# A change to a kernel

A Trainium2 kernel in Tile for eight cores. Each change is traced through the code before it is run; then its result is given, and at the end why.

## The inputs

From the reference program:

~~~python
kernel_name = 'mk_seq_preln_d1_jaxref_r4_847eed'
~~~

The reference program's inputs, by name, type and shape, before any split over the cores:

~~~text
L0_attn_hidden_states: bfloat16 [4, 1024, 512]
L0_attn_attn_norm_w: bfloat16 [512]
L0_attn_q_w: bfloat16 [512, 512]
L0_attn_k_w: bfloat16 [512, 512]
L0_attn_v_w: bfloat16 [512, 1024]
L0_attn_g_w: bfloat16 [512, 1024]
L0_attn_o_w: bfloat16 [1024, 512]
L0_attn_gnorm_w: bfloat16 [128]
L0_attn_mlp_norm_w: bfloat16 [512]
L0_attn_gate_w: bfloat16 [512, 2816]
L0_attn_down_w: bfloat16 [1408, 512]
L0_ffn_w_gate: bfloat16 [512, 2048]
L0_ffn_w_up: bfloat16 [512, 2048]
L0_ffn_w_down: bfloat16 [2048, 512]
~~~

## The kernel

This version passes the check below.

~~~python
import ml_dtypes
import numpy as np
from concourse import bass, mybir
from concourse.libnrt import (
    PhysicalAddress,
    get_dma_mask_from_physical,
    logical_to_physical_core_id,
)
F = mybir.ActivationFunctionType
A = mybir.AluOpType
BF = mybir.dt.bfloat16
F32 = mybir.dt.float32
U16 = mybir.dt.uint16
POOL, SP = mybir.EngineType.Pool, mybir.EngineType.SP
MANUAL = {mybir.EngineType.PE, mybir.EngineType.DVE, mybir.EngineType.Activation}
ORDERED = MANUAL | {POOL}
GROUP = [list(range(8))]
bf16 = ml_dtypes.bfloat16
D, H, DK, DV, T, INTER, FF = 512, 8, 64, 128, 512, 1408, 2048
def input_shard_spec():
    return {"L0_attn_hidden_states": (("core_a", "core_b"), "hbm", None)}
def _peer(arm, r):
    ph = logical_to_physical_core_id(
        arm.logical - arm.logical % 8 + r, arm.node_id_4, trn_type="TRN2"
    )
    return PhysicalAddress.from_phys(ph), get_dma_mask_from_physical(arm.pa.phys, ph)
def _inbound(arm, r):
    ph = logical_to_physical_core_id(
        arm.logical - arm.logical % 8 + r, arm.node_id_4, trn_type="TRN2"
    )
    return bin(get_dma_mask_from_physical(ph, arm.pa.phys)).count("1")
def _tables():
    gamma = 1.0 - 2.0 ** (-5.0 - np.arange(H))
    inv = 1.0 / 10000.0 ** (np.arange(0, DK, 2) / DK)
    p = np.arange(128)
    sgn = np.where(p % 64 < 32, -1.0, 1.0)
    rqs, rks, epss = [], [], []
    for half in range(2):
        t = np.arange(T) + T * half
        ang = t[None, :] * inv[p % 32][:, None]
        cos, sin = np.cos(ang), np.sin(ang) * sgn[:, None]
        rqs.append(np.stack([cos, sin], 1) * DK**-0.5)
        rk = np.zeros((128, 4, 2, T))
        for ft in range(4):
            g = gamma[2 * ft + p // 64][:, None] ** (T - t[None, :].astype(np.float64))
            rk[:, ft, 0] = cos * g
            rk[:, ft, 1] = sin * g
        rks.append(rk)
        ii = (np.arange(4)[None, :] * 128 + p[:, None]).astype(np.float64) + T * half
        split = gamma.reshape(4, 2).T.reshape(H)
        epss.append(1e-6 * split[None, None, :] ** (2.0 * (T - ii[:, :, None])))
    perm = np.zeros((128, 128))
    perm[p, p ^ 32] = 1.0
    caus = (p[None, :] >= p[:, None]).astype(np.float64)
    return (
        np.concatenate(rqs).reshape(256, 1024).astype(bf16),
        np.concatenate(rks).reshape(256, 4096).astype(bf16),
        np.concatenate([np.eye(128), perm, caus], 1).astype(bf16),
        np.concatenate(epss).reshape(256, 32).astype(np.float32),
    )
def kernel(tc, ins, outs):
    nc = tc.nc
    g = {k[3:]: v for k, v in ins.items()}
    x_in, out = g["attn_hidden_states"], outs[0]
    rq_np, rk_np, mats_np, eps_np = _tables()
    rq_d = nc.inline_tensor(rq_np, name="rope_q")
    rk_d = nc.inline_tensor(rk_np, name="rope_k")
    mats_d = nc.inline_tensor(mats_np, name="mats")
    eps_d = nc.inline_tensor(eps_np, name="epst")
    def load(dst, src):
        nc.sync.dma_start(out=dst, in_=src)
    def wview(name):
        return g[name].rearrange("(k p) n -> p k n", p=128)
    with (
        tc.sbuf_pool(name="keep", bufs=1) as kp,
        tc.psum_pool(name="ps", bufs=8) as pp,
    ):
        def psum(dt=F32):
            return pp.tile([128, 512 if dt == F32 else 1024], dt, name="ps", tag="ps")
        warm = kp.tile([128, T], BF, name="warm")
        nc.vector.memset(warm[:], 0.0)
        x = kp.tile([128, 4, D], BF, name="x")
        xs = x_in[0].rearrange("(t p) d -> p t d", p=128)
        mats = kp.tile([128, 384], BF, name="mats_s")
        ident, perm, caus = mats[:, 0:128], mats[:, 128:256], mats[:, 256:384]
        nwa = kp.tile([4, 128], BF, name="nwa")
        nwb = kp.tile([5, 128], BF, name="nwb")
        load(x[:, 0], xs[:, 0])
        load(x[:, 1], xs[:, 1])
        load(mats[:, 0:256], mats_d[:, 0:256])
        load(nwa[:], g["attn_attn_norm_w"].rearrange("(a p) -> a p", p=128))
        epst = kp.tile([128, 4, 8], F32, name="epst_s")
        mhalf = kp.tile([128, 16], F32, name="mhalf")
        nc.vector.memset(mhalf[:], -0.5)
        xp = kp.tile([128, 4, D], F32, name="xp")
        r = kp.tile([128, 4, D], F32, name="r")
        hmT = kp.tile([128, 4, T], BF, name="hmT")
        act = kp.tile([128, 11, T], BF, name="act")
        gate_w = kp.tile([128, 4, 2 * INTER], BF, name="gate_w")
        down_w = kp.tile([128, 11, D], BF, name="down_w")
        wn = kp.tile([128, 16], F32, name="wn")
        V = nc.vector
        ts4 = [slice(t * 128, t * 128 + 128) for t in range(4)]
        def transpose4(dst_ps, src):
            for kt in range(src.shape[-1] // 128):
                nc.tensor.transpose(dst_ps[:, ts(kt)], src[:, ts(kt)], ident)
        def rsqrt(dst, src, eps):
            nc.gpsimd.tensor_scalar(dst, src, eps, None, A.add)
            nc.gpsimd.tensor_tensor(dst, dst, mhalf[:, 0 : dst.shape[-1]], A.pow)
        def ts(i):
            return slice(i * 128, i * 128 + 128)
        def quad(ap_):
            return ap_.rearrange("p (a b) -> p a b", a=4)
        def mlp(ft, lo, hi):
            pg, pu = psum(), psum()
            n = hi - lo
            for dst, off in ((pg, 0), (pu, INTER)):
                for kt in range(4):
                    nc.tensor.matmul(
                        dst[:, 0:n], lhsT=gate_w[:, kt, off + ft * 128 : off + ft * 128 + 128],
                        rhs=hmT[:, kt, lo:hi], start=(kt == 0), stop=(kt == 3),
                    )
            sg = kp.tile([128, T], BF, name="sg", bufs=3)
            nc.scalar.activation(sg[:, 0:n], pg[:, 0:n], F.Silu)
            V.tensor_tensor(act[:, ft, lo:hi], pu[:, 0:n], sg[:, 0:n], A.mult)
        with (
            tc.sbuf_pool(name="attn", bufs=1) as ap,
            tc.manual_schedule(engines=ORDERED),
        ):
            k_w = ap.tile([128, 4, D], BF, name="k_w")
            q_w = ap.tile([128, 4, D], BF, name="q_w")
            v_w = ap.tile([128, 4, 2 * D], BF, name="v_w")
            g_w = ap.tile([128, 4, 2 * D], BF, name="g_w")
            rk = ap.tile([128, 4, 2, T], BF, name="rk")
            rq = ap.tile([128, 2, T], BF, name="rq")
            o_w = ap.tile([128, 8, D], BF, name="o_w")
            load(k_w[:], wview("attn_k_w"))
            load(v_w[:, :, 0:512], wview("attn_v_w")[:, :, 0:512])
            load(x[:, 2], xs[:, 2])
            load(x[:, 3], xs[:, 3])
            load(v_w[:, :, 512:1024], wview("attn_v_w")[:, :, 512:1024])
            load(nwb[0:4, :], g["attn_mlp_norm_w"].rearrange("(a p) -> a p", p=128))
            load(nwb[4:5, :], g["attn_gnorm_w"].rearrange("(a p) -> a p", p=128))
            rows = bass.ds((nc.sync.partition_id() % 2) * 128, 128)
            load(rk[:], rk_d[rows, :].rearrange("p (a b c) -> p a b c", a=4, b=2))
            load(q_w[:], wview("attn_q_w"))
            load(rq[:], rq_d[rows, :].rearrange("p (b c) -> p b c", b=2))
            load(mats[:, 256:384], mats_d[:, 256:384])
            load(g_w[:], wview("attn_g_w"))
            load(epst[:], eps_d[rows, :].rearrange("p (a b) -> p a b", a=4))
            load(o_w[:], wview("attn_o_w"))
            wps = psum()
            def warmup(n, cols):
                for _ in range(n):
                    nc.tensor.matmul(
                        wps[:, 0:cols], lhsT=warm[:, 0:128], rhs=warm[:, 0:cols],
                        start=True, stop=True,
                    )
            mv = ap.tile([128, 4, 2], F32, name="mv")
            sd = ap.tile([128, 4], F32, name="sd")
            rs0 = ap.tile([128, 4], F32, name="rs0")
            r1 = ap.tile([128, 4], F32, name="r1")
            nm = ap.tile([128, 4], F32, name="nm")
            hT3 = ap.tile([128, 3, T], BF, name="hT3")
            hT1 = ap.tile([128, T], BF, name="hT1")
            hT = [hT3[:, k] for k in range(3)] + [hT1[:]]
            sts, xh0 = {}, {}
            def bns(tt):
                sts[tt] = ap.tile([128, 6], F32, name="st", bufs=4)
                V.bn_stats(sts[tt][:], x[:, tt])
            def aggr(tt):
                one = slice(tt, tt + 1)
                V.bn_aggr(mv[:, tt], sts[tt][:])
                V.tensor_scalar(
                    sd[:, one], mv[:, tt, 1:2], 1.0 + 1e-6, 1e-11, A.mult, A.add
                )
                nc.scalar.activation(sd[:, one], sd[:, one], F.Sqrt)
            def normed(tt):
                one = slice(tt, tt + 1)
                V.reciprocal(rs0[:, one], sd[:, one])
                scaled(tt)
            def scaled(tt):
                xh = ap.tile([128, D], BF, name="xh", bufs=4)
                V.tensor_scalar(
                    xh[:], x[:, tt], mv[:, tt, 0:1], rs0[:, tt : tt + 1],
                    A.subtract, A.mult,
                )
                xh0[tt] = xh
            def pool_scale(tt):
                one = slice(tt, tt + 1)
                V.bn_aggr(mv[:, tt], sts[tt][:])
                nc.gpsimd.tensor_scalar(
                    sd[:, one], mv[:, tt, 1:2], 1.0 + 1e-6, 1e-11, A.mult, A.add
                )
                nc.gpsimd.tensor_tensor(rs0[:, one], sd[:, one], mhalf[:, 0:1], A.pow)
            def xtr(tt):
                pt, p1 = psum(BF), psum(BF)
                for kt in range(4):
                    dst = p1[:, 0:128] if kt == 3 else pt[:, ts(kt)]
                    nc.tensor.transpose(dst, xh0[tt][:, ts(kt)], ident)
                xh0[tt] = pt, p1
            def evac(tt):
                pt, p1 = xh0[tt]
                if tt < 2:
                    nc.scalar.activation(
                        hT1[:, ts(tt)], p1[:, 0:128], F.Copy, scale=w1[:, 3:4]
                    )
                else:
                    V.tensor_scalar(hT1[:, ts(tt)], p1[:, 0:128], w1[:, 3:4], None, A.mult)
                V.tensor_tensor(
                    hT3[:, :, ts(tt)], quad(pt[:, 0:512])[:, 0:3],
                    w1[:, 0:3].unsqueeze(2).broadcast_to([128, 3, 128]), A.mult,
                )
            kr = ap.tile([128, 4, T], BF, name="kr")
            qr = ap.tile([128, 4, T], BF, name="qr")
            v = ap.tile([128, 4, 2 * D], BF, name="v")
            gs = ap.tile([128, 4, 2 * D], BF, name="gs")
            raws = {}
            def projmm(w, ft, lo, hi):
                p1 = psum()
                for kt in range(4):
                    nc.tensor.matmul(
                        p1[:, 0 : hi - lo], lhsT=w[:, kt, ts(ft)], rhs=hT[kt][:, lo:hi],
                        start=(kt == 0), stop=(kt == 3),
                    )
                return p1
            def projraw(p1, key, lo, hi):
                if key not in raws:
                    raws[key] = ap.tile([128, T], BF, name="raw", bufs=6)
                nc.scalar.activation(raws[key][:, lo:hi], p1[:, 0 : hi - lo], F.Copy)
            def proj(w, ft, key, lo, hi):
                projraw(projmm(w, ft, lo, hi), key, lo, hi)
            def swap(key, lo=0, hi=T, copy=nc.gpsimd.tensor_copy, blocks=range(4)):
                raw = raws[key]
                if ("s", key) not in raws:
                    raws["s", key] = ap.tile([128, T], BF, name="sw", bufs=5)
                sw = raws["s", key]
                for b in blocks:
                    c = b ^ 1
                    copy(
                        sw[b * 32 : b * 32 + 32, lo:hi], raw[c * 32 : c * 32 + 32, lo:hi]
                    )
            def turn(raw, cs):
                t1 = ap.tile([128, T], BF, name="t1", bufs=6)
                V.tensor_tensor(t1[:], raw[:], cs, A.mult)
                return t1
            def krope(ft):
                key = "k", ft
                t1 = turn(raws.pop(key), rk[:, ft, 0])
                t2 = turn(raws.pop(("s", key)), rk[:, ft, 1])
                V.tensor_tensor(kr[:, ft], t1[:], t2[:], A.add)
            qts = {}
            def qcos(ft):
                qts[ft] = turn(raws.pop(("q", ft)), rq[:, 0])
            def qsin(ft):
                t1 = turn(raws.pop(("s", ("q", ft))), rq[:, 1])
                qts[ft] = qts[ft], t1
            def qadd(ft):
                t1, t2 = qts.pop(ft)
                V.tensor_tensor(qr[:, ft], t1[:], t2[:], A.add)
            def tokproj(w, dst, fn, tt, hf):
                p1 = psum()
                cols = slice(hf * 512, hf * 512 + 512)
                for kt in range(4):
                    nc.tensor.matmul(
                        p1[:], lhsT=hT[kt][:, ts(tt)], rhs=w[:, kt, cols],
                        start=(kt == 0), stop=(kt == 3),
                    )
                nc.scalar.activation(dst[:, tt, cols], p1[:], fn)
            snap = [ap.tile([128, 512], BF, name=f"snap{i}") for i in range(4)]
            recv = ap.tile([128, 512], BF, name="recv")
            nc.gpsimd.memset(recv[:], 0.0)
            kT = ap.tile([128, 4, D], BF, name="kT")
            U = []
            def state(tt):
                U.append(psum())
                for h in range(8):
                    rows = slice(h % 2 * 64, h % 2 * 64 + 64)
                    nc.tensor.matmul(
                        U[tt][rows, ts(h // 2)],
                        lhsT=kT[:, tt, h * 64 : h * 64 + 64], rhs=v[:, tt, ts(h)],
                        start=True, stop=True,
                    )
            def prefix(tt):
                if tt:
                    V.tensor_tensor(snap[tt][:], U[tt][:], snap[tt - 1][:], A.add)
                else:
                    nc.scalar.activation(snap[0][:], U[0][:], F.Copy)
            def ktrans_ft(tt):
                pt = psum(BF)
                for ft in range(4):
                    nc.tensor.transpose(pt[:, ts(ft)], kr[:, ft, ts(tt)], ident)
                if tt < 2:
                    V.tensor_copy(kT[:, tt], pt[:, 0:512])
                else:
                    nc.scalar.activation(kT[:, tt], pt[:, 0:512], F.Copy)
            def gp(i):
                tokproj(g_w, gs, F.Silu, i // 2, i % 2)
            def vp(i):
                tokproj(v_w, v, F.Copy, i // 2, i % 2)
            def kp_(ft, lo, hi):
                proj(k_w, ft, ("k", ft), lo, hi)
            def qp(ft):
                qraw(ft, qmm(ft))
            def qmm(ft):
                return projmm(q_w, ft, 0, T)
            def qraw(ft, p1):
                projraw(p1, ("q", ft), 0, T)
            def shift():
                nc.gpsimd.tensor_tensor(nm[:], mv[:, :, 0], r1[:], A.mult)
                nc.gpsimd.tensor_scalar(nm[:], nm[:], -1.0, None, A.mult)
            def base(c):
                one = slice(c, c + 1)
                nc.scalar.activation(
                    xp[:, c], x[:, c], F.Identity, scale=r1[:, one], bias=nm[:, one]
                )
            bns(0)
            aggr(0)
            warmup(8, 512)
            pw = psum(BF)
            nc.tensor.transpose(pw[:, 0:4], nwa[:], ident[0:4, 0:4])
            w1, w2, wgn = wn[:, 0:4], wn[:, 4:8], wn[:, 8:9]
            warmup(1, 128)
            normed(0)
            xtr(0)
            V.tensor_copy(w1, pw[:, 0:4])
            bns(1)
            evac(0)
            aggr(1)
            normed(1)
            warmup(1, 512)
            for ft in range(4):
                kp_(ft, 0, 128)
            with tc.collective(
                replica_groups=GROUP, shared_outs=[recv[:]], sems=1,
                alternate_barrier_sems=True,
            ) as cc:
                xtr(1)
                evac(1)
                vp(0)
                bns(2)
                pool_scale(2)
                bns(3)
                pool_scale(3)
                scaled(2)
                for ft in range(4):
                    kp_(ft, 128, 256)
                scaled(3)
                for ft in range(3):
                    swap(("k", ft), 0, 256)
                vp(2)
                nc.scalar.activation(sd[:, 2:3], sd[:, 0:1], F.Silu)
                xtr(2)
                evac(2)
                vp(1)
                xtr(3)
                pw2 = psum(BF)
                nc.tensor.transpose(pw2[:, 0:5], nwb[:], ident[0:5, 0:5])
                evac(3)
                V.tensor_copy(wn[:, 4:9], pw2[:, 0:5])
                vp(3)
                for ft in range(4):
                    kp_(ft, 256, 512)
                    if ft < 3:
                        swap(("k", ft), 256, 512)
                swap(("k", 3), copy=nc.scalar.copy)
                vp(4)
                for ft in (0, 1, 3, 2):
                    krope(ft)
                vp(5)
                qp(0)
                swap(("q", 0))
                vp(6)
                vp(7)
                qp(1)
                swap(("q", 1))
                for tt in range(4):
                    ktrans_ft(tt)
                qcos(0)
                qsin(0)
                qp(2)
                swap(("q", 2))
                for tt in range(4):
                    state(tt)
                prefix(0)
                qadd(0)
                qcos(1)
                prefix(1)
                qsin(1)
                prefix(2)
                qadd(1)
                prefix(3)
                qp(3)
                swap(("q", 3), copy=nc.scalar.copy, blocks=(0, 1))
                swap(("q", 3), blocks=(2, 3))
                qcos(2)
                qsin(2)
                qcos(3)
                qadd(2)
                qsin(3)
                qadd(3)
                for arm in tc.SwitchCoreId([POOL], n=128):
                    me = arm.logical % 8
                    if me % 2 == 0:
                        pa, mask = _peer(arm, me + 1)
                        cc.remote_dma(
                            recv[:],
                            snap[3][:],
                            remote_sem=cc.sems[0],
                            pid=pa.pnc, routing_id=pa.rid, dma_engine_mask=mask,
                        )
                    else:
                        cc.wait_entry_barrier(synchronizes=[recv[:]])
                        cc.wait_inc(
                            cc.sems[0], _inbound(arm, me - 1), acquire=[recv[:]]
                        )
            nc.gpsimd.memset(gate_w[:, 0, 0:1], 0.0)
            nc.gpsimd.memset(down_w[:, 0, 0:1], 0.0)
            load(gate_w[:], wview("attn_gate_w"))
            load(down_w[:], wview("attn_down_w"))
            Tc = [recv]
            def carry(c):
                s = ap.tile([128, 512], BF, name=f"Tc{c}")
                nc.gpsimd.tensor_tensor(s[:], snap[c - 1][:], recv[:], A.add)
                Tc.append(s)
            scs, pos, ogs = {}, {}, {}
            scp = {}
            def scores(c, fts=range(4)):
                if 0 in fts:
                    scs[c] = ap.tile([128, 2, 4, 128], BF, name="sc", bufs=4)
                    scp[c] = psum(), psum()
                for u in range(2):
                    rows = slice(u * 64, u * 64 + 64)
                    for i in fts:
                        nc.tensor.matmul(
                            scp[c][u][:, ts(i)], lhsT=kr[rows, i, ts(c)],
                            rhs=qr[rows, i, ts(c)], start=True, stop=True,
                        )
                for u in range(2 if 3 in fts else 0):
                    V.tensor_tensor(
                        scs[c][:, u], quad(scp[c][u][:]),
                        caus.unsqueeze(1).broadcast_to([128, 4, 128]), A.mult,
                    )
            def cross(c, fts=range(4)):
                if 0 in fts:
                    pos[c, 0], pos[c, 1] = psum(), psum()
                for i in fts:
                    for u in range(2):
                        rows = slice(u * 64, u * 64 + 64)
                        nc.tensor.matmul(
                            pos[c, u][:, ts(i)], lhsT=qr[rows, i, ts(c)],
                            rhs=Tc[c][rows, ts(i)],
                            start=(i == 0), stop=False, skip_group_check=True,
                        )
            def attend(c):
                sc = scs.pop(c)
                for u in range(2):
                    for i in range(4):
                        nc.tensor.matmul(
                            pos[c, u][:, ts(i)],
                            lhsT=sc[:, u, i], rhs=v[:, c, ts(2 * i + u)],
                            start=False, stop=True, skip_group_check=True,
                        )
            def squares(c, u):
                ss = ap.tile([128, 4], F32, name="ss", bufs=6)
                rs = ap.tile([128, 4], F32, name="rs", bufs=6)
                for i in range(4):
                    jk = ap.tile([128, 128], BF, name="jk", bufs=2)
                    nc.scalar.activation(
                        jk[:], pos[c, u][:, ts(i)], F.Square, scale=DV**-0.5,
                        accum_out=ss[:, i : i + 1],
                    )
                nc.gpsimd.tensor_tensor(
                    ss[:], ss[:], epst[:, c, u * 4 : u * 4 + 4], A.add
                )
                nc.gpsimd.tensor_tensor(rs[:], ss[:], mhalf[:, 0:4], A.pow)
                rss[c, u] = rs
            rss = {}
            def ogate(c, u):
                if u == 0:
                    ogs[c] = ap.tile([128, 2 * D], BF, name="og", bufs=2)
                rs, p1 = rss.pop((c, u)), pos.pop((c, u))
                for i in range(4):
                    V.scalar_tensor_tensor(
                        ogs[c][:, ts(u * 4 + i)], p1[:, ts(i)], rs[:, i : i + 1],
                        gs[:, c, ts(2 * i + u)], A.mult, A.mult,
                    )
            oTs, ops_, hms = {}, {}, {}
            def otrans(c, us=(0, 1)):
                if c not in oTs:
                    pt = psum(BF)
                    p1 = psum(BF)[:, 0:512] if c == 3 else pt[:, 512:1024]
                    oTs[c] = (pt[:, 0:512], p1), [
                        ap.tile([128, 4, 128], BF, name=f"oT{u}", bufs=3)
                        for u in range(2)
                    ]
                for u in us:
                    transpose4(oTs[c][0][u], ogs[c][:, u * 512 : u * 512 + 512])
            def half(t, u):
                return t[u][:].rearrange("p a b -> p (a b)")
            def oTa(c):
                pts, oT = oTs[c]
                nc.scalar.activation(half(oT, 0), pts[0], F.Copy, scale=wgn)
            def oTb(c):
                pts, oT = oTs[c]
                V.tensor_scalar(half(oT, 1), pts[1], wgn, None, A.mult)
            def oproj(c, us=(0, 1)):
                if 0 in us:
                    ops_[c] = psum()
                for u, i in ((u, i) for u in us for i in range(4)):
                    nc.tensor.matmul(
                        ops_[c][:], lhsT=oTs[c][1][u][:, i], rhs=o_w[:, 2 * i + u],
                        start=(u + i == 0), stop=(u == 1 and i == 3),
                    )
            def resid(c):
                V.tensor_tensor(r[:, c], ops_.pop(c)[:], xp[:, c], A.add)
            def rsq(c):
                jk2 = ap.tile([128, D], BF, name="jk2")
                s2 = ap.tile([128, 3], F32, name="s2", bufs=4)
                nc.scalar.activation(
                    jk2[:], r[:, c], F.Square, scale=D**-0.5, accum_out=s2[:, 0:1]
                )
                rsqrt(s2[:, 1:2], s2[:, 0:1], 1e-6)
                rss[c] = s2
            def hmid(c):
                hm = ap.tile([128, D], BF, name="hm", bufs=2)
                V.tensor_scalar(hm[:], r[:, c], rss.pop(c)[:, 1:2], None, A.mult)
                hms[c] = hm
            def htrans(c):
                pt = psum(BF)
                transpose4(pt, hms.pop(c))
                V.tensor_tensor(
                    hmT[:, :, ts(c)], quad(pt[:, 0:512]),
                    w2.unsqueeze(2).broadcast_to([128, 4, 128]), A.mult,
                )
                nc.gpsimd.tensor_tensor(r[:, c], r[:, c], x[:, c], A.add)
            gp(0)
            gp(1)
            gp(2)
            rsqrt(r1[:], mv[:, :, 1], 1e-5)
            shift()
            base(0)
            carry(1)
            carry(2)
            carry(3)
            for fts in ((0, 1, 2), (3,)):
                scores(0, fts)
                scores(1, fts)
                cross(0, fts)
            gp(3)
            attend(0)
            squares(0, 0)
            squares(0, 1)
            cross(1)
            scores(2)
            attend(1)
            squares(1, 0)
            squares(1, 1)
            gp(4)
            ogate(0, 0)
            gp(5)
            ogate(0, 1)
            gp(6)
            base(1)
            cross(2)
            scores(3)
            otrans(0)
            oTa(0)
            attend(2)
            squares(2, 0)
            squares(2, 1)
            ogate(1, 0)
            oTb(0)
            ogate(1, 1)
            cross(3)
            attend(3)
            squares(3, 0)
            squares(3, 1)
            ogate(2, 0)
            oproj(0)
            otrans(1)
            oTa(1)
            ogate(2, 1)
            oTb(1)
            gp(7)
            resid(0)
            otrans(2)
            oTa(2)
            oTb(2)
            rsq(0)
            ogate(3, 0)
            oproj(1)
            resid(1)
            rsq(1)
            hmid(0)
            oproj(2, [0])
            otrans(3, [0])
            oTa(3)
            base(2)
            ogate(3, 1)
            oproj(2, [1])
            hmid(1)
            otrans(3, [1])
            oTb(3)
            htrans(0)
            oproj(3, [0])
            resid(2)
            htrans(1)
            oproj(3, [1])
            rsq(2)
            base(3)
            hmid(2)
            resid(3)
            rsq(3)
            mlp(0, 0, 256)
            mlp(1, 0, 256)
            htrans(2)
            hmid(3)
            mlp(2, 0, 256)
            mlp(3, 0, 256)
            mlp(4, 0, 256)
            htrans(3)
            for ft in range(5, 11):
                mlp(ft, 0, 256)
            for ft in range(11):
                mlp(ft, 256, 512)
        with (
            tc.sbuf_pool(name="ffn", bufs=1, reuse_waits="tile") as fp,
            tc.manual_schedule(engines=MANUAL),
        ):
            parts = [(0, 0, 512), (1, 0, 512)]
            parts += [(tt, lo, lo + 256) for tt in (2, 3) for lo in (0, 256)]
            every = [
                fp.tile([128, 8, hi - lo], BF, name=f"every{i}")
                for i, (tt, lo, hi) in enumerate(parts)
            ]
            h2T = fp.tile([128, 4, T], BF, name="h2T")
            wg = fp.tile([128, 4, FF], BF, name="wg")
            wu = fp.tile([128, 4, FF], BF, name="wu")
            wd = fp.tile([128, 4, 4, D], BF, name="wd")
            load(wg[:], wview("ffn_w_gate"))
            load(wu[:], wview("ffn_w_up"))
            load(
                wd[:],
                g["ffn_w_down"].rearrange("(b p q) n -> p b q n", p=128, q=4),
            )
            xhs = {}
            def mdown(tt, *mid):
                p1 = psum()
                for ft in range(11):
                    if ft == 4:
                        for fn, arg in mid:
                            fn(arg)
                    nc.tensor.matmul(
                        p1[:], lhsT=act[:, ft, ts(tt)], rhs=down_w[:, ft],
                        start=(ft == 0), stop=(ft == 10),
                    )
                V.tensor_tensor(r[:, tt], p1[:], r[:, tt], A.add)
                st = fp.tile([128, 6], F32, name="st2", bufs=2)
                mv2 = fp.tile([128, 4], F32, name="mv2", bufs=4)
                V.bn_stats(st[:], r[:, tt])
                V.bn_aggr(mv2[:, 0:2], st[:])
                rsqrt(mv2[:, 3:4], mv2[:, 1:2], 1e-5)
                xh = fp.tile([128, D], BF, name="xh2", bufs=2)
                V.tensor_scalar(
                    xh[:], r[:, tt], mv2[:, 0:1], mv2[:, 3:4], A.subtract, A.mult
                )
                xhs[tt] = xh
            def xtrans(tt):
                pt = psum(BF)
                transpose4(pt, xhs.pop(tt))
                nc.scalar.activation(h2T[:, :, ts(tt)], quad(pt[:, 0:512]), F.Copy)
            wgv = wg[:].rearrange("p k (b n q) -> p k b q n", b=4, q=4)
            wuv = wu[:].rearrange("p k (b n q) -> p k b q n", b=4, q=4)
            hhs, hss = {}, {}
            def gateup(gb, q, lo, hi):
                n = hi - lo
                w = 256 // n
                if q == 0:
                    hhs[gb, lo] = (
                        fp.tile([128, 4, 256], BF, name="hh", bufs=3),
                        fp.tile([128, 4, 256], BF, name="a", bufs=3),
                    )
                hh, a = (t_[:, q : q + w, 0:n] for t_ in hhs[gb, lo])
                pg, pu = psum(), psum()
                for dst, wv in ((pg, wgv), (pu, wuv)):
                    for i in range(w):
                        for kt in range(4):
                            nc.tensor.matmul(
                                dst[:, i * n : i * n + n],
                                lhsT=wv[:, kt, gb, q + i], rhs=h2T[:, kt, lo:hi],
                                start=(i == 0 and kt == 0), stop=(kt == 3),
                                skip_group_check=True,
                            )
                sg = kp.tile([128, T], BF, name="sg", bufs=3)
                nc.scalar.activation(sg[:, 0:256], pg[:, 0:256], F.Silu)
                def grp(t_):
                    return t_[:, 0:256].rearrange("p (i t) -> p i t", i=w)
                def mult():
                    V.tensor_tensor(hh, grp(pu), grp(sg), A.mult)
                def mag():
                    nc.scalar.activation(a, hh, F.Abs)
                return mult, mag
            def flip(dst, src):
                nc.scalar.activation(dst, src, F.Copy, scale=-1.0, bias=1.0)
            def sparsify(gb, lo, hi, eng):
                hh, a = hhs.pop((gb, lo))
                n = hi - lo
                sl = slice(0, n)
                def tmp(name, *shape, bufs=2):
                    return fp.tile([128, *shape, 256], BF, name=name, bufs=bufs)[..., sl]
                hs = fp.tile([128, 4, 256], BF, name="hs", bufs=6)
                for tt in range(lo // 128, hi // 128):
                    hss[gb, tt] = hs[:, :, tt * 128 - lo : tt * 128 - lo + 128]
                av = a[:].rearrange("p (i j) t -> p i j t", j=2)[:, :, :, sl]
                mx, mn, g2 = tmp("mx", 2), tmp("mn", 2), tmp("g2", 2, 2)
                dd, D2 = tmp("dd", 2, bufs=1), tmp("D2", 2)
                kpm = tmp("kpm", 2, 2)
                V.tensor_tensor(mx, av[:, :, 0], av[:, :, 1], A.max)
                V.tensor_tensor(mn, av[:, :, 0], av[:, :, 1], A.min)
                V.tensor_tensor(g2[:, :, 1], av[:, :, 0], av[:, :, 1], A.is_ge)
                flip(g2[:, :, 0], g2[:, :, 1])
                yield
                V.tensor_tensor(dd[:, 0], mn[:, 0], mx[:, 1], A.is_ge)
                V.tensor_tensor(dd[:, 1], mn[:, 1], mx[:, 0], A.is_gt)
                V.tensor_tensor(D2, dd, dd[:, ::-1], A.subtract)
                yield
                V.tensor_tensor(
                    kpm, D2.unsqueeze(2).broadcast_to([128, 2, 2, n]), g2, A.is_ge
                )
                yield
                eng.tensor_tensor(
                    hs[:, :, sl], hh[:, :, sl], kpm.rearrange("p i j t -> p (i j) t"),
                    A.mult,
                )
            def sparsify_last(gb, lo, hi):
                hh, a = (t_[:, :, 0 : hi - lo] for t_ in hhs[gb, lo])
                n = hi - lo
                def tmp(name, *shape, bufs=2):
                    return fp.tile([128, *shape, 256], BF, name=name, bufs=bufs)[..., 0:n]
                hs = hss[gb, lo // 128] = tmp("hs", 4, bufs=6)
                mx, mn, g2 = tmp("mx", 2), tmp("mn", 2), tmp("g2", 2, 2)
                dd, D2 = tmp("dd", 2, bufs=1), tmp("D2", 2)
                kpm = tmp("kpm", 2, 2)
                def comp(dst, i, op):
                    V.tensor_tensor(dst, a[:, 2 * i], a[:, 2 * i + 1], op)
                def compare(i):
                    comp(mx[:, i], i, A.max)
                    comp(mn[:, i], i, A.min)
                    comp(g2[:, i, 1], i, A.is_ge)
                    flip(g2[:, i, 0], g2[:, i, 1])
                compare(0)
                yield
                V.tensor_scalar(
                    a[:, 2:4].bitcast(U16), hh[:, 2:4].bitcast(U16), 0x7FFF, None,
                    A.bitwise_and,
                )
                compare(1)
                V.tensor_tensor(dd[:, 0], mn[:, 0], mx[:, 1], A.is_ge)
                V.tensor_tensor(dd[:, 1], mn[:, 1], mx[:, 0], A.is_gt)
                V.tensor_tensor(D2, dd, dd[:, ::-1], A.subtract)
                for i in range(2):
                    V.tensor_tensor(
                        kpm[:, i], D2[:, i].unsqueeze(1).broadcast_to([128, 2, n]),
                        g2[:, i], A.is_ge,
                    )
                for i in range(2):
                    pr = slice(2 * i, 2 * i + 2)
                    V.tensor_tensor(hs[:, pr], hh[:, pr], kpm[:, i], A.mult)
            pd = {}
            def down(gb, tt, halves=((0, 512),)):
                for lo, hi in halves:
                    key = tt, lo
                    if key not in pd:
                        pd[key] = psum()
                    for q in range(4):
                        nc.tensor.matmul(
                            pd[key][:, 0 : hi - lo],
                            lhsT=hss[gb, tt][:, q], rhs=wd[:, gb, q, lo:hi],
                            start=(gb == 0 and q == 0), stop=(gb == 3 and q == 3),
                            skip_group_check=True,
                        )
            mdown(0)
            mdown(1)
            mdown(2)
            mdown(3, (xtrans, 0), (xtrans, 1))
            mags = []
            def flush():
                while mags:
                    mags.pop()()
            def unit(gb, lo, hi, sparse, after=None, dense=0, eng=V, lag=False):
                steps = iter(sparse or ())
                for q in range(0, 4, 256 // (hi - lo)):
                    mult, mag = gateup(gb, q, lo, hi)
                    if dense != 2:
                        next(steps, None)
                    mult()
                    flush()
                    mags.append(mag)
                    if dense:
                        for _ in range(dense % 2 + dense // 2 * 2):
                            next(steps, None)
                    for fn, *args in (after or {}).get(q, ()):
                        fn(*args)
                if not lag:
                    flush()
                return sparsify(gb, lo, hi, eng)
            def finish(cc, i):
                tt, lo, hi = parts[i]
                ob = every[i][:, 0]
                acc = pd[tt, lo][:, 0 : hi - lo]
                if i == 3:
                    nc.scalar.activation(ob, acc, F.Copy)
                elif i > 3:
                    V.tensor_tensor(ob, acc, r[:, tt, lo:hi], A.add)
                else:
                    raw = fp.tile([128, 512], F32, name="raw", bufs=2)[:, 0 : hi - lo]
                    nc.scalar.activation(raw, acc, F.Copy)
                    nc.gpsimd.tensor_tensor(ob, raw, r[:, tt, lo:hi], A.add)
                for arm in tc.SwitchCoreId([POOL, SP], n=128):
                    me = arm.logical % 8
                    if me:
                        pa, mask = _peer(arm, 0)
                        cc.remote_dma(
                            every[i][:, me], ob, remote_sem=cc.sems[i],
                            pid=pa.pnc, routing_id=pa.rid, dma_engine_mask=mask,
                            local_sem=cc.sems[6],
                        )
                    else:
                        if i == 0:
                            cc.wait_entry_barrier(synchronizes=[])
                        cc.wait_inc(
                            cc.sems[i], sum(_inbound(arm, q) for q in range(1, 8)),
                            acquire=[every[i][:]],
                        )
                        nc.sync.dma_start(
                            out=out.rearrange("b (s c p) d -> p (b s) c d", s=2, p=128)[
                                :, :, tt, lo:hi
                            ],
                            in_=every[i][:],
                        )
            sp = unit(0, 0, 256, None)
            for e in every:
                nc.gpsimd.memset(e[:], 0.0)
            rb = fp.tile([128, 256], BF, name="rb")
            nc.gpsimd.tensor_copy(rb[:], r[:, 2, 256:512])
            xtrans(2)
            xtrans(3)
            with tc.collective(
                replica_groups=GROUP, shared_outs=[e[:] for e in every], sems=7,
                alternate_barrier_sems=True,
            ) as cc:
                def pair(gb, tt):
                    return {1: [(down, gb, tt)], 3: [(down, gb, tt + 1)]}
                sp = unit(1, 0, 256, sp)
                sp = unit(2, 0, 256, sp, pair(0, 0))
                sp = unit(3, 0, 256, sp, pair(1, 0))
                kw = dict(dense=1)
                sp = unit(0, 256, 384, sp, {2: [(down, 2, 0)]}, **kw)
                sp = unit(1, 256, 384, sp, {2: [(down, 2, 1)]}, **kw)
                cuts = [c[1:] for c in parts[4:]]
                sp = unit(2, 256, 384, sp, {2: [(down, 3, 0)]}, **kw)
                sp = unit(3, 256, 384, sp, {0: [(finish, cc, 0)], 2: [(down, 3, 1)]}, **kw)
                sp = unit(
                    0, 384, 512, sp, {0: [(finish, cc, 1)], 2: [(down, 0, 2, cuts)]}, **kw
                )
                sp = unit(1, 384, 512, sp, {2: [(down, 1, 2, cuts)]}, **kw)
                sp = unit(
                    2, 384, 512, sp, {2: [(down, 2, 2, cuts)]}, eng=nc.gpsimd, **kw
                )
                mult, mag = gateup(3, 0, 384, 512)
                last = sparsify_last(3, 384, 512)
                next(sp)
                mult()
                mag()
                next(sp)
                next(sp)
                mult, _ = gateup(3, 2, 384, 512)
                down(3, 2, cuts)
                nc.tensor.matmul(
                    pd[2, 256][:, 0:256], lhsT=ident, rhs=rb[:],
                    start=False, stop=True, skip_group_check=True,
                )
                finish(cc, 2)
                next(sp, None)
                next(last)
                mult()
                finish(cc, 3)
                down(0, 3, cuts)
                down(1, 3, cuts)
                for _ in last:
                    pass
                for i, cut in enumerate(cuts):
                    down(2, 3, [cut])
                    down(3, 3, [cut])
                    finish(cc, 4 + i)
                for arm in tc.SwitchCoreId([POOL], n=128):
                    if arm.logical % 8:
                        _, mask = _peer(arm, 0)
                        cc.wait_inc(
                            cc.sems[6], bin(mask).count("1") * len(parts),
                            acquire_for_writing=[e[:, 0] for e in every],
                            block_collective=True,
                        )
~~~

## The check

Each version is built for the chip and then run in the instruction-level simulator with its race detector on. The run must end, and the outputs must be finite and agree with the reference within bounds. A version can fail by a data race, a semaphore race, a deadlock, NaN or inf, wrong values, a read of memory that it has not written, or a refusal by the build. The simulator fills memory that was never written with NaN and refuses most reads of bytes that still belong to an earlier tile. Tile gives a tile its slot at its first write; tiles of one tag take their slots in the order in which the code first writes them, while other ready work may be reordered; a deadlock over slots is found when the kernel is built.

## Change 1, to the kernel above

~~~diff
--- before.py
+++ after.py
@@ -85,7 +85,8 @@
         ident, perm, caus = mats[:, 0:128], mats[:, 128:256], mats[:, 256:384]
         nwa = kp.tile([4, 128], BF, name="nwa")
         nwb = kp.tile([5, 128], BF, name="nwb")
-        load(x[:, 0], xs[:, 0])
+        load(x[:, 0, 0:256], xs[:, 0, 0:256])
+        load(x[:, 0, 256:512], xs[:, 0, 256:512])
         load(x[:, 1], xs[:, 1])
         load(mats[:, 0:256], mats_d[:, 0:256])
         load(nwa[:], g["attn_attn_norm_w"].rearrange("(a p) -> a p", p=128))
@@ -157,24 +158,27 @@
                         start=True, stop=True,
                     )
             mv = ap.tile([128, 4, 2], F32, name="mv")
+            tiny = ap.tile([128, 1], F32, name="tiny")
+            V.memset(tiny[:], 1e-11)
             sd = ap.tile([128, 4], F32, name="sd")
             rs0 = ap.tile([128, 4], F32, name="rs0")
             r1 = ap.tile([128, 4], F32, name="r1")
             nm = ap.tile([128, 4], F32, name="nm")
-            hT3 = ap.tile([128, 3, T], BF, name="hT3")
-            hT1 = ap.tile([128, T], BF, name="hT1")
-            hT = [hT3[:, k] for k in range(3)] + [hT1[:]]
+            hT2 = ap.tile([128, 2, T], BF, name="hT01")
+            hTs = [ap.tile([128, T], BF, name=f"hT{k}") for k in (2, 3)]
+            hT = [hT2[:, k] for k in range(2)] + [t_[:] for t_ in hTs]
             sts, xh0 = {}, {}
             def bns(tt):
-                sts[tt] = ap.tile([128, 6], F32, name="st", bufs=4)
-                V.bn_stats(sts[tt][:], x[:, tt])
+                n = 2 if tt == 0 else 1
+                sts[tt] = ap.tile([128, n, 6], F32, name=f"st{tt}")
+                for i in range(n):
+                    V.bn_stats(sts[tt][:, i], x[:, tt, i * D // n : (i + 1) * D // n])
             def aggr(tt):
                 one = slice(tt, tt + 1)
                 V.bn_aggr(mv[:, tt], sts[tt][:])
-                V.tensor_scalar(
-                    sd[:, one], mv[:, tt, 1:2], 1.0 + 1e-6, 1e-11, A.mult, A.add
-                )
-                nc.scalar.activation(sd[:, one], sd[:, one], F.Sqrt)
+                nc.scalar.activation(
+                    sd[:, one], mv[:, tt, 1:2], F.Sqrt, scale=1.0 + 1e-6, bias=tiny[:]
+                )
             def normed(tt):
                 one = slice(tt, tt + 1)
                 V.reciprocal(rs0[:, one], sd[:, one])
@@ -196,21 +200,21 @@
             def xtr(tt):
                 pt, p1 = psum(BF), psum(BF)
                 for kt in range(4):
-                    dst = p1[:, 0:128] if kt == 3 else pt[:, ts(kt)]
+                    dst = (pt, p1)[kt // 2][:, ts(kt % 2)]
                     nc.tensor.transpose(dst, xh0[tt][:, ts(kt)], ident)
                 xh0[tt] = pt, p1
             def evac(tt):
                 pt, p1 = xh0[tt]
-                if tt < 2:
-                    nc.scalar.activation(
-                        hT1[:, ts(tt)], p1[:, 0:128], F.Copy, scale=w1[:, 3:4]
-                    )
-                else:
-                    V.tensor_scalar(hT1[:, ts(tt)], p1[:, 0:128], w1[:, 3:4], None, A.mult)
                 V.tensor_tensor(
-                    hT3[:, :, ts(tt)], quad(pt[:, 0:512])[:, 0:3],
-                    w1[:, 0:3].unsqueeze(2).broadcast_to([128, 3, 128]), A.mult,
-                )
+                    hT2[:, :, ts(tt)], pt[:, 0:256].rearrange("p (a b) -> p a b", a=2),
+                    w1[:, 0:2].unsqueeze(2).broadcast_to([128, 2, 128]), A.mult,
+                )
+                for k in range(2):
+                    dst, src, w = hTs[k][:, ts(tt)], p1[:, ts(k)], w1[:, k + 2 : k + 3]
+                    if tt < 2:
+                        nc.scalar.activation(dst, src, F.Copy, scale=w)
+                    else:
+                        V.tensor_scalar(dst, src, w, None, A.mult)
             kr = ap.tile([128, 4, T], BF, name="kr")
             qr = ap.tile([128, 4, T], BF, name="qr")
             v = ap.tile([128, 4, 2 * D], BF, name="v")
~~~

### Trace

1. The diff in order.
   - `load(x[:, 0], ...)` becomes two loads, columns 0:256 and 256:512 of `x[:, 0]`.
   - A new tile `tiny` [128,1] F32 is added, set by `V.memset` to 1e-11.
   - `hT3` [128,3,512] and `hT1` become `hT2` [128,2,512] (name "hT01") and two tiles "hT2", "hT3". The list `hT` is rebuilt.
   - `bns` now uses tiles `st{tt}` of [128,n,6], with n=2 for token tile 0 and n=1 otherwise.
   - `aggr` drops the Vector `tensor_scalar`; the Sqrt takes scale and bias.
   - `xtr` puts transposes 0,1 in bank `pt` and 2,3 in bank `p1`.
   - `evac` multiplies two blocks on Vector and copies two blocks on Scalar (tt<2) or Vector.

2. The split load. `xs[:, 0, 0:256]` and `xs[:, 0, 256:512]` are both [128,256] bf16, matching their destinations, with 512-byte runs. Together they cover columns 0..511 of `x[:, 0]`. Are later readers held for both? `bns(0)` reads each half separately; `scaled(0)` reads `x[:, 0]` whole; `base(0)` and `htrans` also read it whole. Tile records writers by region, so the whole-row readers depend on both DMAs. The partitions are dim 0. No byte of the row is left unwritten.

3. `bns` by hand. For tt=0: n=2; i=0 gives `0*512//2 : 1*512//2` = 0:256, and i=1 gives 256:512. Outputs are `sts[0][:, 0]` and `sts[0][:, 1]`, [128,6] each, 12 floats in all. For tt=1, 2, 3: n=1, slice 0:512, output `sts[tt][:, 0]`, [128,6]. All statistics bytes are written before `bn_aggr` reads `sts[tt][:]`.

4. Can `bn_aggr` take [128,2,6]? It formerly received [128,6], one record from one `bn_stats`; it now receives two contiguous records of equal element count (256 each). Aggregating such records is what the instruction does, and the 12 floats are contiguous in a partition. With equal counts, the combined mean and variance are those of the 512 columns even if weights were ignored. The Trainium skill does not say what input rank the builder insists on, so a small build risk stays; the values are right. For n=1 the contents equal the old ones, and `pool_scale(2)` and `pool_scale(3)` read the same six floats.

5. Slots of the statistics. The old tag "st" had 4 buffers; the new names st0..st3 are four tags with one buffer each, and `bns` is called once for each of 0, 1, 2, 3. So no tag is reused and no release is waited for. The name "st2" also appears in the `ffn` pool, but that is another pool with its own slots, just as "raw" is used in both.

6. `tiny`. Its writer is `V.memset(tiny[:], 1e-11)`, emitted before `bns(0)` on the Vector order, and its only readers are `aggr(0)` and `aggr(1)`. The cross-engine wait is Tile's. The dtype is F32, one value per partition, a legal bias operand: the ScalarE page of the Trainium skill allows a per-partition pointer for bias, and the scale here is an immediate.

7. `aggr` arithmetic. Before: sd = var*(1+1e-6)+1e-11, then Sqrt. After: Sqrt(fma(var, 1+1e-6, 1e-11)). The ScalarE page states that the affine is a fused multiply-add ahead of the lookup, so only a rounding differs. Who else read the intermediate `sd`? `normed` reads `sd` after Sqrt; the Silu table warm-up reads `sd[:, 0:1]`, still written by `aggr(0)`. `pool_scale` writes columns 2 and 3 itself. Nothing loses its writer.

8. Removed wait. The old Sqrt waited on the Vector `tensor_scalar`; the new one waits on `bn_aggr`, whose output `mv[:, tt, 1:2]` it reads. `bn_aggr(mv[:, 1])` writes other columns of `mv` than the Sqrt of tile 0 reads, so no reader meets a changed value. `mv[:, tt]` is never rewritten.

9. `xtr` banks. kt=0: `pt[:, 0:128]`; kt=1: `pt[:, 128:256]`; kt=2: `p1[:, 0:128]`; kt=3: `p1[:, 128:256]`. Each is a bf16 128-column transpose, even length, starting at byte 0 or 256. The PSUM page says such a transpose clears the bank's written bits and overwrites, never accumulating; the first block's data survives the second's clear because only bits are cleared. Nothing accumulates in these two banks while they are held.

10. `evac` shapes. The Vector call: output `hT2[:, :, ts(tt)]` is [128,2,128]; input `pt[:, 0:256]` split a=2 is [128,2,128]; weights broadcast to [128,2,128]. One PSUM input only. Then k=0: `hTs[0]` from `p1[:, 0:128]` with `w1[:, 2:3]`; k=1: `hTs[1]` from `p1[:, 128:256]` with `w1[:, 3:4]`. Feature blocks 0, 1, 2, 3 meet weights 0, 1, 2, 3, and `hT` lists them in that order for `projmm` and `tokproj`.

11. Can Scalar and Vector meet in one bank? For tt=0,1 Vector reads only `pt` and Scalar only `p1`, which are separate `psum()` tiles, each a full 2 KiB bank. For tt=2,3 both banks are read by Vector alone. PE writes come earlier through data dependencies, and a later owner of the slot waits for the release after both Scalar reads.

12. Coverage and stale names. `hT3` and `hT1` appear nowhere outside the replaced lines and the `hT` list. tt = 0..3 fills columns 0:512 of all four blocks. `kp_(ft, 0, 128)` after `evac(0)` reads only columns 0:128; `kp_(ft, 128, 256)` follows `evac(1)`; `kp_(ft, 256, 512)` follows `evac(3)`. `w1` is copied by Vector before `evac(0)`.

13. Could the queues form a cycle? PSUM tiles are taken in the same number and order: two per `xtr`. Scalar: Sqrt(0) waits `bn_aggr(0)`; `evac(0)` copies wait PE transposes and `w1`; Sqrt(1) waits `bn_aggr(1)`. Vector: reciprocal(0) waits Sqrt(0); `evac(0)`'s multiply waits PE; reciprocal(1) waits Sqrt(1), whose Scalar predecessors wait only on earlier PE and Vector work. Every wait points backwards in program order.

14. Space. The hT tiles total 4096 bytes per partition before and after; statistics and `tiny` add under 200 bytes. The sum of both open pools is near 204,000 bytes against about 212,992, so the growth fits.

15. Weighing. Nothing found reads unwritten bytes, shares a bank or breaks an order. The riskiest new access is `bn_aggr` over the two-record tile of token tile 0, closed by the loop writing `sts[tt][:, i]` for both i; a builder rank check is the residual doubt. The forecast is a pass.

Verdict before the run: it passes the check (chance of passing: 92 in 100).

### Result

The version passed the check.

## Why change 1 passed

A near version deadlocked:

~~~text
concourse.bass_interp.DeadlockException: Deadlock detected!
Tile hT2_158 (needed by I-200, InstActivation from kernel.py::215) is waiting for a slot of tag 'hT2' (without tag= or offset=, a tile's tag is its name) of pool 'attn' (bufs=1); all of that tag's slots are held by hT2_157.
If the tiles on a line above must be live at the same time, raise bufs= for their tag or give some of them another tag.
Core 0, ins I-201, InstActivation from kernel.py::215 deadlocked waiting for instruction I-200, InstActivation from kernel.py::215 to start in instruction I-201
[cut]
~~~

From that version to this one:

~~~diff
--- before.py
+++ after.py
@@ -165,5 +165,5 @@
             r1 = ap.tile([128, 4], F32, name="r1")
             nm = ap.tile([128, 4], F32, name="nm")
-            hT2 = ap.tile([128, 2, T], BF, name="hT2")
+            hT2 = ap.tile([128, 2, T], BF, name="hT01")
             hTs = [ap.tile([128, T], BF, name=f"hT{k}") for k in (2, 3)]
             hT = [hT2[:, k] for k in range(2)] + [t_[:] for t_ in hTs]
~~~

The change allocates three hT tiles in pool `attn`, which has `bufs=1`, and all three stay live until the last projections (`tokproj` with `g_w`) read them. The easy break is the name. `hTs = [ap.tile([128, T], BF, name=f"hT{k}") for k in (2, 3)]` yields names "hT2" and "hT3". The pair tile is held in the Python variable `hT2`, but its name is "hT01", so it makes a tag of its own. The rule comes from the message: without `tag=` or `offset=`, a tile's tag is its name.

In the near version the pair tile was also named "hT2". Two tiles then shared one slot. The message says that `hT2_158`, needed by an Activation, waits for a slot held by `hT2_157`. Likely these are `hTs[0]` and the pair tile: `evac(0)` first writes the pair on Vector, then `hTs[0]` by `nc.scalar.activation(dst, src, F.Copy, scale=w)`. The pair tile is released only after its last reader, and each projection reads all four blocks of `hT`, so the release cannot come before the write that waits for it. With "hT01", the tags hT01, hT2 and hT3 hold one tile each.

On a chip. No chip run of this version is shown, and a pass in the simulator leaves that open.

The trace in hindsight. The forecast was right. Step 12 settles which columns are written before they are read, and step 9 that no transposed block is lost, but no step decides the real risk: step 1 notes `(name "hT01")` without comparing it with "hT2" and "hT3". Step 5 applies the one-tag test to the statistics tiles only. Step 13 asks about a cycle but counts only PSUM tiles and queue order. Step 14's total "near 204,000 bytes" is given without its terms. The pass settles step 4's doubt: the builder took `V.bn_aggr(mv[:, tt], sts[tt][:])` with a [128,2,6] input.

To carry over. When a change splits or renames tiles in a `bufs=1` pool whose tiles all have `name=` and no `tag=`, expand every generated name such as `f"hT{k}"` and compare it with the other `name=` strings, not with the Python variables: two tiles that must be live together need different tags or a higher `bufs=` for their tag.
